# A change to a kernel

A Trainium2 kernel in raw Bass. Each change is traced through the code before it is run; then its result is given, and at the end why.

## The inputs

The reference program's inputs, by name, type and shape:

~~~text
x: float32 [8, 128, 128]
ctx_1024: float32 [8, 128, 128]
fside_BxSxS2_0: float32 [8, 128, 128]
mask_1x1xSxS2_ic1: int32 [1, 1, 128, 128]
mask_1x1xSxS2_ik0: int32 [1, 1, 128, 128]
L0_attn_gamma: float32 [128]
L0_attn_beta: float32 [128]
L0_attn_w_qkv: float32 [384, 128]
L0_xattn_Wk: float32 [128, 128]
L0_xattn_bk: float32 [128]
L0_xattn_Wv: float32 [128, 128]
L0_xattn_bv: float32 [128]
L0_xattn_Wo: float32 [128, 128]
L0_xattn_bo: float32 [128]
L0_xattn_gammas: float32 [16, 1, 1]
L0_ffn_w1: float32 [512, 128]
L0_ffn_b1: float32 [512]
L0_ffn_w2: float32 [128, 512]
L0_ffn_b2: float32 [128]
L1_attn_Wq: float32 [128, 1024]
L1_attn_Wk: float32 [128, 1024]
L1_attn_Wv: float32 [128, 1024]
L1_attn_W_pre_th: float32 [16, 16]
L1_attn_W_post_th: float32 [16, 16]
L1_attn_mem_k: float32 [16, 4, 64]
L1_attn_mem_v: float32 [16, 4, 64]
L1_attn_head_scale_params: float32 [1, 16, 1, 1]
L1_attn_Wg: float32 [128, 1024]
L1_attn_bg: float32 [1024]
L1_attn_Wo: float32 [1024, 128]
L1_xattn_Wq: float32 [128, 128]
L1_xattn_bq: float32 [128]
L1_xattn_Wk: float32 [128, 128]
L1_xattn_bk: float32 [128]
L1_xattn_Wv: float32 [128, 128]
L1_xattn_bv: float32 [128]
L1_xattn_Wo: float32 [128, 128]
L1_xattn_bo: float32 [128]
L1_ffn_attn_mask: bool [512, 512]
L1_ffn_Wg: float32 [128, 16]
L1_ffn_Wq: float32 [16, 128, 64]
L1_ffn_bq: float32 [16, 64]
L1_ffn_Wkv: float32 [16, 128, 128]
L1_ffn_bkv: float32 [16, 128]
L1_ffn_Wo: float32 [16, 64, 128]
L1_ffn_bo: float32 [128]
L1_ffn_ln_g: float32 [128]
L1_ffn_ln_b: float32 [128]
L2_attn_in_w: float32 [128, 512]
L2_attn_in_b: float32 [512]
L2_attn_conv_w: float32 [4, 1, 256]
L2_attn_conv_b: float32 [256]
L2_attn_A: float32 [256, 16]
L2_attn_Dp: float32 [256]
L2_attn_B_w: float32 [256, 16]
L2_attn_B_b: float32 [16]
L2_attn_C_w: float32 [256, 16]
L2_attn_C_b: float32 [16]
L2_attn_dt_w: float32 [256, 256]
L2_attn_dt_b: float32 [256]
L2_attn_out_w: float32 [256, 128]
L2_attn_out_b: float32 [128]
L2_xattn_w_q: float32 [128, 128]
L2_xattn_b_q: float32 [128]
L2_xattn_w_k: float32 [128, 128]
L2_xattn_b_k: float32 [128]
L2_xattn_w_v: float32 [128, 128]
L2_xattn_b_v: float32 [128]
L2_xattn_w_o: float32 [128, 128]
L2_xattn_b_o: float32 [128]
L2_ffn_w_gate: float32 [384, 128]
L2_ffn_w_up: float32 [384, 128]
L2_ffn_w_down: float32 [128, 384]
L3_attn_Wq: float32 [128, 128]
L3_attn_bq: float32 [128]
L3_attn_Wk: float32 [128, 128]
L3_attn_bk: float32 [128]
L3_attn_Wv: float32 [128, 128]
L3_attn_bv: float32 [128]
L3_attn_Wo: float32 [128, 128]
L3_attn_bo: float32 [128]
L3_xattn_Wq: float32 [128, 128]
L3_xattn_bq: float32 [128]
L3_xattn_Wk: float32 [128, 128]
L3_xattn_bk: float32 [128]
L3_xattn_Wv: float32 [128, 128]
L3_xattn_bv: float32 [128]
L3_xattn_Wo: float32 [128, 128]
L3_xattn_bo: float32 [128]
L3_xattn_prefix_k: float32 [16, 10, 8]
L3_xattn_prefix_v: float32 [16, 10, 8]
L3_ffn_Ws1: float32 [128, 64]
L3_ffn_Ws2: float32 [64, 128]
L3_ffn_W1: float32 [8, 128, 64]
L3_ffn_W2: float32 [8, 64, 128]
L3_ffn_Wr: float32 [128, 8]
~~~

## The kernel

This version passes the check below. Parts that the changes do not touch are left out, as marked.

~~~python
from contextlib import ExitStack
import numpy as np
import concourse.bass as bass
from concourse import mybir
F32, BF16, F16, F8, I32 = (mybir.dt.float32, mybir.dt.bfloat16, mybir.dt.float16,
                           mybir.dt.float8e4, mybir.dt.int32)
ALU = mybir.AluOpType
ACT = mybir.ActivationFunctionType
AX = mybir.AxisListType
LAYERS = 12
CLEAR_BEFORE = (2, 5, 8)
B, S, D = 8, 128, 128
H, DH = 16, 8
HH = 4
HALF = 8
# ... lines 16 to 28 left out
class Scope:
    sems = []
    def __init__(self, nc, name):
        self.nc, self.name, self.stack = nc, name, ExitStack()
# ... lines 33 to 36 left out
    def sb(self, name, shape, dt=F32):
        return self.stack.enter_context(self.nc.sbuf_tensor(f"{self.name}_{name}", shape, dt))
    def ps(self, name, shape, dt=F32):
        return self.stack.enter_context(self.nc.psum_tensor(f"{self.name}_{name}", shape, dt))
    def sem(self, name):
        sem = self.nc.alloc_semaphore(f"{self.name}_{name}")
        Scope.sems.append(sem)
        return sem
# ... lines 45 to 48 left out
def inverse_root(pool, cm, var, out, eps_set, out_set, count):
    n = out.shape[1]
    pool.tensor_tensor(out, var, cm.eps[:, 0:n], ALU.add).then_inc(eps_set, 1)
    pool.wait_ge(eps_set, count)
    pool.tensor_tensor(out, out, cm.minus_half[:, 0:n], ALU.pow).then_inc(out_set, 1)
# ... lines 54 to 57 left out
def bcast_last(ap, n):
    return ap.unsqueeze(2).broadcast_to([ap.shape[0], ap.shape[1], n])
# ... lines 60 to 82 left out
def offsets():
    at, spans, n = {}, {}, 0
    for seg, items in COLS.items():
        first = n
# ... lines 87 to 95 left out
class LayerNorm:
    def __init__(self, sc):
        self.r = sc.sb("ln_r", [128, D])
        self.stats = sc.sb("ln_stats", [128, 6])
        self.mv = sc.sb("ln_mv", [128, 2])
        self.rstd = sc.sb("ln_rstd", [128, 1])
        self.xn = sc.sb("ln_xn", [128, D])
        self.y_read = sc.sem("ln_y_read")
        self.step = sc.sem("ln_step")
        self.var_set = sc.sem("ln_var_set")
        self.eps_set = sc.sem("ln_eps_set")
        self.rstd_set = sc.sem("ln_rstd_set")
        self.xn_set = sc.sem("ln_xn_set")
        self.xT_mm = sc.sem("ln_xT_mm")
        self.xT_set = sc.sem("ln_xT_set")
        self.x_stored = sc.sem("ln_x_stored")
    def dve_stats(self, dve, nc, cm, y, b):
        after(dve, self.xn_set, b)
        nc.vector.tensor_tensor(self.r[:], y, cm.x[:, b, :], ALU.add).then_inc(self.y_read, 1)
        dve.wait_ge(self.y_read, b + 1)
        nc.vector.bn_stats(self.stats[:], self.r[:]).then_inc(self.step, 1)
        cm.stand_alone(dve)
        dve.wait_ge(self.step, b + 1)
        nc.vector.bn_aggr(self.mv[:], self.stats[:]).then_inc(self.var_set, 1)
    def dve_scale(self, dve, nc, cm, b):
        dve.wait_ge(self.rstd_set, b + 1)
        after(dve, self.xT_mm, b)
        after(dve, self.x_stored, b)
        nc.vector.tensor_scalar(self.xn[:], self.r[:], self.mv[:, 0:1], self.rstd[:], ALU.subtract,
                                ALU.mult).then_inc(self.xn_set, 1)
    def pe_transpose(self, nc, pe, cm, out, b):
        pe.wait_ge(self.xn_set, b + 1)
        after(pe, self.xT_set, b)
        nc.tensor.transpose(out, self.xn[:], cm.ident).then_inc(self.xT_mm, 1)
    def act_copy(self, act, nc, cm, out, b):
        act.wait_ge(self.xT_mm, b + 1)
        nc.scalar.activation(cm.xT[:, b, :], out, ACT.Copy).then_inc(self.xT_set, 1)
    def pool_store(self, pool, cm, b):
        pool.wait_ge(self.var_set, b + 1)
# ... lines 135 to 140 stand in the diff
        r = sc.sb("r", [128, B, D])
        stats, mv, rstd = sc.sb("stats", [128, B, 6]), sc.sb("mv", [128, B, 2]), sc.sb("rstd", [128, B])
        r_set, stats_set, mv_set, eps_set, rstd_set, xn_set, xT_mm, xT_set = (
            sc.sem(n) for n in ("r_set", "stats_set", "mv_set", "eps_set", "rstd_set", "xn_set", "xT_mm", "xT_set"))
        halves = [slice(0, PART), slice(PART, B)]
        with nc.Block() as block:
            @block.vector
            def _(dve):
                for n, half in enumerate(halves):
                    nc.vector.tensor_tensor(r[:, half, :], y[:, half, :], cm.x[:, half, :], ALU.add).then_inc(r_set, 1)
                    dve.wait_ge(r_set, n + 1)
                    for b in range(half.start, half.stop):
                        nc.vector.bn_stats(stats[:, b, :], r[:, b, :]).then_inc(stats_set, 1)
                    for b in range(half.start, half.stop):
                        dve.wait_ge(stats_set, b + 1)
                        nc.vector.bn_aggr(mv[:, b, :], stats[:, b, :]).then_inc(mv_set, 1)
                for n, half in enumerate(halves):
                    dve.wait_ge(rstd_set, n + 1)
                    for b in range(half.start, half.stop):
                        nc.vector.tensor_scalar(cm.x[:, b, :], r[:, b, :], mv[:, b, 0:1], rstd[:, b:b + 1],
                                                ALU.subtract, ALU.mult).then_inc(xn_set, 1)
            @block.gpsimd
            def _(pool):
                for n, half in enumerate(halves):
                    pool.wait_ge(mv_set, PART * (n + 1))
                    inverse_root(pool, cm, mv[:, half, 1], rstd[:, half], eps_set, rstd_set, n + 1)
            @block.tensor
            def _(pe):
                for b in range(B):
                    pe.wait_ge(xn_set, b + 1)
                    nc.tensor.transpose(nT_ps[:, b, :], cm.x[:, b, :], cm.ident).then_inc(xT_mm, 1)
            @block.scalar
            def _(act):
                for n, half in enumerate(halves):
                    act.wait_ge(xT_mm, PART * (n + 1))
                    nc.scalar.activation(cm.xT[:, half, :], nT_ps[:, half, :], ACT.Copy).then_inc(xT_set, 1)
def attention(nc, cm, name, kv="x", bias=False, mask=None, project=True, rope=False, prefix=False, src="x"):
    xT = cm.xnT if src == "xn" else cm.xT
    kvT = cm.ctxT if kv == "ctx" else xT
    scale = DH ** -0.5
    steps = 5 if prefix else 4
    w = lambda n: cm.col(f"{name}_{n}")
    with Scope(nc, name) as sc:
# ... lines 184 to 188 left out
        v_ps, y_ps, oT_ps, nT_ps = (row_bank[:, n * D:(n + 1) * D] for n in range(4))
# ... lines 190 to 228 left out
        with nc.Block() as block:
            @block.gpsimd
            def _(pool):
                for n in range(2):
                    pool.memset(v[n][:], 0.0).then_inc(zero_set, 1)
                for n in range(2):
                    pool.wait_ge(zero_set, n + 1)
                    pool.memset(v[n][:, :, DH:DH + 1], 1.0).then_inc(consts_set, 1)
                if project:
                    cm.need(pool, name)
                    pool.tensor_tensor(cm.x[:], cm.x[:], bcast_mid(w("bo"), B), ALU.add).then_inc(skip_set, 1)
                for b in range(B):
                    ln.pool_store(pool, cm, b)
            @block.tensor
            def _(pe):
# ... lines 244 to 256 left out
                def score(b):
                    pe.wait_ge(qk_set, b + 1)
                    after(pe, diff_set, 2 * b)
                    bank = lambda g: scores[:, g // 2, HH * (g % 2):HH * (g % 2) + HH, :]
# ... lines 261 to 515 left out
def distance_attention(nc, cm, name, kv="x", bias=False, mask=None, project=True, rope=False,
              prefix=False, distance=False, src="x"):
    xT = cm.xnT if src == "xn" else cm.xT
    kvT = cm.ctxT if kv == "ctx" else xT
    scale = DH ** -0.5
# ... lines 521 to 526 left out
        v_ps, y_ps = bankC[:, 0:D], bankC[:, D:2 * D]
        oT_ps, nT_ps = bankD[:, 0:D], bankD[:, D:2 * D]
# ... lines 529 to 571 left out
        oT_mm, oT_set, y_mm = sc.sem("oT_mm"), sc.sem("oT_set"), sc.sem("y_mm")
# ... lines 573 to 1012 left out
def quantized_ffn(nc, cm):
# ... lines 1014 to 1016 left out
    with Scope(nc, name) as sc:
        h_ps = [sc.ps(f"h_ps{n}", [128, 512]) for n in range(3)]
        y_ps, nT_ps, b2_ps = sc.ps("y_ps", [128, B, D]), sc.ps("nT_ps", [128, B, S]), sc.ps("b2_ps", [128, 512])
# ... lines 1020 to 1025 left out
        h_mm, h_set, y_mm, y_set = sc.sem("h_mm"), sc.sem("h_set"), sc.sem("y_mm"), sc.sem("y_set")
        with nc.Block() as block:
            @block.vector
            def _(dve):
# ... lines 1030 to 1042 left out
                for half in range(2):
                    part = slice(4 * half, 4 * half + 4)
# ... lines 1045 to 1068 left out
def expert_ffn(nc, cm):
    name = "l3f"
    UNITS = [(half, c) for half in range(2) for c in range(CH3 + 1)]
    with Scope(nc, name) as sc:
        h_ps = [sc.ps(f"h_ps{n}", [128, 512]) for n in range(2)]
        share_ps = [sc.ps(f"share_ps{n}", [128, 512]) for n in range(2)]
        y_ps, nT_ps = sc.ps("y_ps", [128, B, D]), sc.ps("nT_ps", [128, B, S])
# ... lines 1076 to 1087 left out
        with nc.Block() as block:
            @block.tensor
            def _(pe):
# ... lines 1091 to 1102 left out
                def spread(u):
                    half, c = UNITS[u]
                    n = routed(u)
                    if c < CH3:
                        if n >= 2:
                            pe.wait_ge(weighted, n - 1)
                        nc.tensor.matmul(share_ps[n % 2][:], sel[:, 2 * c:2 * c + 2, :].rearrange("p e f -> p (e f)"),
                                         shareT[:, half * 512:half * 512 + 512], start=True,
                                         stop=True).then_inc(spread_mm, 1)
# ... lines 1112 to 1134 left out
            def _(act):
                act.wait_ge(v, LESS_READY)
                nc.scalar.activation(ex[:], ex[:], ACT.Exp).then_inc(exp_set, 1)
                for u, (half, c) in enumerate(UNITS):
                    act.wait_ge(h_mm, u + 1)
                    out = h[rows(c), c, half * 512:half * 512 + 512]
                    nc.scalar.activation(out, h_ps[u % 2][rows(c), :], ACT.Relu).then_inc(relu_set, 1)
                    act.wait_ge(relu_set, u + 1)
                    nc.scalar.activation(out, out, ACT.Square).then_inc(h_set, 1)
            @block.vector
            def _(dve):
                done = [0]
                def step(ins):
                    done[0] += 1
                    ins.then_inc(v, 1)
                    dve.wait_ge(v, done[0])
# ... lines 1151 to 1158 left out
                step(nc.vector.tensor_tensor(ex[:, :, 0:EXPERTS], logit[:], bcast_last(top[:, :, 0], EXPERTS),
                                             ALU.subtract))
                step(nc.vector.tensor_tensor(ex[:, :, EXPERTS], top[:, :, 1], top[:, :, 0], ALU.subtract))
                assert done[0] == LESS_READY
                step(nc.vector.tensor_tensor(high[:], logit[:], bcast_last(top[:, :, 1], EXPERTS), ALU.is_ge))
                dve.wait_ge(exp_set, 1)
                step(nc.vector.tensor_scalar(den[:], ex[:, :, EXPERTS], 1.0, None, ALU.add))
                step(nc.vector.reciprocal(den[:], den[:]))
                step(nc.vector.tensor_tensor(whole[:], ex[:, :, 0:EXPERTS], bcast_last(den[:], EXPERTS), ALU.mult))
# ... lines 1168 to 1171 left out
                step(nc.vector.tensor_copy(shareT[:], nT_ps[0:EXPERTS, :, :].rearrange("p b t -> p (b t)")))
                for u, (half, c) in enumerate(UNITS):
# ... lines 1174 to 1178 left out
                        nc.vector.tensor_tensor(out, out, share_ps[n % 2][:], ALU.mult).then_inc(weighted, 1)
        residual_norm(nc, cm, f"{name}_ln", y_ps, nT_ps)
LESS_READY = 2 + B + 2
SHARES_READY = LESS_READY + 6
CH2 = 3
BLOCK, BLOCKS = 32, 3 * CH2 * 4
ROUND = 1.5 * 2.0 ** 23
# ... lines 1186 to 1303 stand in the diff
    name = "l2a"
    with Scope(nc, name) as sc:
        b_ps, c_ps = sc.ps("b_ps", [128, B * S]), sc.ps("c_ps", [128, B * S])
        acc_ps = [sc.ps(f"acc_ps{c}", [128, B * S]) for c in range(CH)]
        xz = sc.sb("xz", [128, CH, B, S + TAPS - 1])
        gate, conv, act_in = (sc.sb(n, [128, CH, B, S]) for n in ("gate", "conv", "act_in"))
# ... lines 1310 to 1320 left out
        zeroed, mm = sc.sem("zeroed"), sc.sem("mm")
# ... lines 1322 to 1325 left out
        flat = lambda z: z[:].rearrange("p c b t -> p (c b t)")
# ... lines 1327 to 1329 left out
        halves = (slice(0, SPAN), slice(SPAN, 2 * SPAN))
        bx_ps = lambda n: b_ps[:, halves[n % 2]]
        with nc.Block() as block:
            @block.gpsimd
            def _(pool):
                pool.memset(xz[:], 0.0).then_inc(zeroed, 1)
                pool.memset(decay[:], 0.0).then_inc(zeroed, 1)
            @block.tensor
            def _(pe):
                cm.need(pe, name)
                xs = cm.xT[:].rearrange("p b t -> p (b t)")
                for m in range(4):
                    for half in range(2):
                        cols = slice(half * 512, half * 512 + 512)
# ... lines 1344 to 1348 left out
                for m in range(CH):
                    for half in range(2):
                        cols = slice(half * 512, half * 512 + 512)
# ... lines 1352 to 1356 left out
                for half in range(2):
                    cols = slice(half * 512, half * 512 + 512)
# ... lines 1359 to 1405 left out
                for b in range(B):
                    y_ps = b_ps[:, b * D:(b + 1) * D]
# ... lines 1408 to 1413 left out
            def _(act):
# ... lines 1415 to 1442 left out
                def scale_ident(s):
                    after(act, bx_mm, 2 * CH * (s - 1))
                    for b in range(B):
                        last = nc.scalar.activation(diag[:, s % 2, b, :], cm.ident, ACT.Identity,
                                                    scale=bT[:, b, s:s + 1])
                    last.then_inc(diag_set, 1)
                def decays(s, c):
                    k = CH * s + c
                    after(act, hs_set, 2 * (k - 1))
                    nc.scalar.activation(decay[:, k % 2, :, 1:S], dt[:, c, :, 1:S], ACT.Exp,
                                         scale=cm.col("l2a_A")[:, c * ST + s:c * ST + s + 1]).then_inc(decay_set, 1)
# ... lines 1454 to 1470 left out
                def step(ins):
                    done[0] += 1
                    ins.then_inc(v, 1)
                    dve.wait_ge(v, done[0])
# ... lines 1475 to 1547 left out
        gb_ps, nT_ps = sc.ps("gb_ps", [128, 512]), sc.ps("nT_ps", [128, B, S])
        gb = sc.sb("gb", [128, 2, D])
        y = sc.sb("y", [128, B, D])
        stats, mv, rstd = sc.sb("stats", [128, B, 6]), sc.sb("mv", [128, B, 2]), sc.sb("rstd", [128, B])
        gb_mm, gb_set, stats_set, mv_set, eps_set, rstd_set, y_set = (
            sc.sem(n) for n in ("gb_mm", "gb_set", "stats_set", "mv_set", "eps_set", "rstd_set", "y_set"))
        with nc.Block() as block:
            @block.gpsimd
            def _(pool):
                cm.need(pool, "const")
                pool.wait_ge(mv_set, B)
                inverse_root(pool, cm, mv[:, :, 1], rstd[:], eps_set, rstd_set, 1)
            @block.tensor
            def _(pe):
                nc.tensor.matmul(gb_ps[:, 0:2 * D], cm.ones_row, cm.row("l1f_ln"), start=True,
                                 stop=True).then_inc(gb_mm, 1)
# ... lines 1564 to 1587 left out
TCH = H * E1 // 128
ROWS_K = 16
# ... lines 1590 to 1601 left out
def mixed_scores(nc, cm, scores_dram, v_all):
    with Scope(nc, "l1p") as sc:
# ... lines 1604 to 1609 left out
        norm = sc.sb("norm", [128, 2, H])
# ... lines 1611 to 1621 left out
        pair = lambda t, c: t[:, 2 * c:2 * c + 2, :].rearrange("p h e -> p (h e)")
        FILLS = ((0, 3), (3, 3), (6, 2))
        with nc.Block() as block:
            @block.sync
            def _(sp):
                for t, name, sem in ((wq, "l1a_wq", wq_in), (wk, "l1a_wk", wk_in), (wv, "l1a_wv", wv_in)):
                    sp.dma_start(t[:], cm.A[name]).then_inc(sem, 16)
                with sp.Fori(0, B) as b:
                    sp.wait_ge(dots_act, 3 * b + 3)
                    sp.wait_ge(dots_dve, 3 * b + 3)
                    sp.dma_start(scores_dram[b].rearrange("g i j -> i g j"), dots[:]).then_inc(stored, 16)
                sp.wait_ge(stored, 16 * B)
            @block.gpsimd
            def _(pool):
                cm.need(pool, "const")
                pool.wait_ge(mem_dve, 2)
                pool.tensor_tensor(mem_norm[:], mem_norm[:], cm.minus_half[0:32, 0:2], ALU.pow).then_inc(mem_inv, 1)
# ... lines 1639 to 1645 left out
            def _(pe):
                cm.need(pe, "l1a")
                def project(out, w, b):
                    for half in range(2):
                        cols = slice(half * 512, half * 512 + 512)
                        last = nc.tensor.matmul(out[:, cols], cm.xT[:, b, :], w[:, cols], start=True, stop=True)
                    return last
                for b in range(-1, B):
# ... lines 1654 to 1684 left out
                    for f, (c0, n) in enumerate(FILLS):
# ... lines 1686 to 1688 left out
                        for c in range(c0, c0 + n):
                            for odd in range(2):
                                part = slice(64 * odd, 64 * odd + 64)
# ... lines 1692 to 1720 left out
            def _(dve):
# ... lines 1722 to 1725 left out
                nc.vector.tensor_reduce(mem_norm[:], mem[:], AX.X, ALU.add).then_inc(clip_mem, 1)
# ... lines 1727 to 1729 left out
                nc.vector.tensor_tensor(mem[:], mk, bcast_last(mem_norm[:], E1), ALU.mult).then_inc(mem_dve, 2)
# ... lines 1731 to 1739 left out
                def iteration(b, nxt, cur):
# ... lines 1741 to 1744 left out
                    if nxt:
                        for n in range(2):
                            dve.wait_ge(sq_set, 2 * b + 3 + n)
                            after(dve, normed, 2 * b + 2)
                            nc.vector.tensor_reduce(norm[:, n, :], heads(squares[:, n, :]), AX.X,
                                                    ALU.add).then_inc(sum_set, 1)
                        dve.wait_ge(sum_set, 2 * b + 4)
                        nc.vector.tensor_scalar(norm[:], norm[:], 1e-24, None, ALU.max).then_inc(clip_set, 1)
# ... lines 1753 to 1755 left out
                    if nxt:
                        dve.wait_ge(length_set, b + 2)
                        nc.vector.reciprocal(norm[:], norm[:]).then_inc(inv_set, 1)
                        dve.wait_ge(inv_set, b + 2)
                        nc.vector.tensor_tensor(qn[:], heads(q_ps[:]), bcast_last(norm[:, 0, :], E1),
# ... lines 1761 to 1763 left out
                    if nxt:
                        nc.vector.tensor_tensor(kn[:], heads(k_ps[:]), bcast_last(norm[:, 1, :], E1),
                                                ALU.mult).then_inc(normed, 1)
                    if cur:
                        copy_dots(b, 2)
                steps(dve, iteration)
def block_width(k):
    return ROWS_K * (k + 1) + MEM
# ... lines 1772 to 1777 stand in the diff
        at_ps = [sc.ps(f"at_ps{n}", [128, 4, 128]) for n in range(2)]
        mem_ps = sc.ps("mem_ps", [128, 512])
        pre, post = sc.sb("pre", [128, 128]), sc.sb("post", [128, 128])
        score, weight = sc.sb("score", [128, 2, ROWS_K * J]), sc.sb("weight", [128, 2, ROWS_K * J])
        minus = sc.sb("minus", [128, ROWS_K * J])
# ... lines 1783 to 1788 stand in the diff
        (pad_set, mats_set, mix_mm, mix_set, causal_set, max_set, neg_set, exp_set, minus_set, kth,
         taken, bound_set, kept, recip_set, weights_set, at_mm, at_set, mem_mm, mem_set, mem_stored) = (sc.sem(n) for n in names)
        loaded_rows = [sc.sem(f"loaded_rows{k}") for k in range(BLOCKS_K)]
        def block_of(buf, k):
            w = block_width(k)
            return buf[:, 0:ROWS_K * w].rearrange("p (i j) -> p i j", i=ROWS_K)
# ... lines 1795 to 1797 left out
        with nc.Block() as block:
            @block.sync
            def _(sp):
                for k in ORDER_K:
                    r = slice(ROWS_K * k, ROWS_K * (k + 1))
                    sp.dma_start(rows[:, r, :], scores_dram.rearrange("b g i j -> (b g) i j")[:, r, :]) \
                        .then_inc(loaded_rows[k], 16)
                sp.wait_ge(mem_set, BLOCKS_K)
                sp.dma_start(mem_dram, mem_w[:]).then_inc(mem_stored, 16)
                sp.wait_ge(mem_stored, 16)
            @block.gpsimd
            def _(pool):
                for n, k in enumerate(ORDER_K):
# ... lines 1811 to 1815 left out
                    part = block_of(score[:, n % 2, :], k)[:, :, w - ROWS_K:]
                    pool.affine_select(out=part, in_=part, compare_op=ALU.is_ge, fill=LOWEST, base=0,
# ... lines 1818 to 1857 left out
            def _(act):
                def copy_mixed(n):
# ... lines 1860 to 1863 left out
                    for f in range(fills[n]):
                        u = filled[n] + f
                        act.wait_ge(mix_mm, u + 1)
                        nc.scalar.activation(score[:, n % 2, f * m * w:(f + 1) * m * w], mix_ps[u % 4][:, 0:m * w],
                                             ACT.Copy).then_inc(mix_set, 1)
# ... lines 1869 to 1877 left out
                def copy_again(n):
                    k = ORDER_K[n]
                    act.wait_ge(mem_mm, n + 1)
                    nc.scalar.activation(mem_w[:, :, ROWS_K * k:ROWS_K * (k + 1)],
                                         mem_ps[:, 0:MEM * ROWS_K].rearrange("p (m i) -> p m i", m=MEM),
                                         ACT.Copy).then_inc(mem_set, 1)
                    for f in range(ROWS_K // 4):
# ... lines 1885 to 1887 left out
                        nc.scalar.activation(rows[:, i:i + 4, 0:128], at_ps[u % 2][:], ACT.Copy).then_inc(at_set, 1)
# ... lines 1889 to 1894 left out
                    if n:
                        copy_again(n - 1)
            @block.vector
            def _(dve):
                cm.need(dve, "l1a")
                nc.vector.scalar_tensor_tensor(out=pre[:], in0=cm.col("l1a_pre"), scalar=QK_SCALE,
# ... lines 1901 to 1906 stand in the diff
                    k = ORDER_K[n]
                    dve.wait_ge(causal_set, n + 1)
                    if n >= 2:
                        dve.wait_ge(exp_set, n - 1)
                    nc.vector.tensor_reduce(neg_max[:, n % 2, :], block_of(score[:, n % 2, :], k), AX.X,
                                            ALU.max).then_inc(max_set, 1)
# ... lines 1913 to 1916 left out
                for n, k in enumerate(ORDER_K):
# ... lines 1918 to 1971 left out
def mixed_output(nc, cm, mem_dram, rows, v_all):
    with Scope(nc, "l1o") as sc:
        o_ps = [sc.ps(f"o_ps{n}", [128, 1024]) for n in range(2)]
        g_ps = sc.ps("g_ps", [128, 1024])
        y_ps, nT_ps = sc.ps("y_ps", [128, 512]), sc.ps("nT_ps", [128, 512])
# ... lines 1977 to 1980 left out
        gate, og = sc.sb("gate", [128, TCH, S]), sc.sb("og", [128, TCH, S])
        names = ("w_in", "mem_in", "wo_set", "g_mm", "g_add", "g_set", "o_mm", "og_set", "y_mm")
        (w_in, mem_in, wo_set, g_mm, g_add, g_set, o_mm, og_set, y_mm) = (sc.sem(n) for n in names)
        flat = lambda z: z[:].rearrange("p c t -> p (c t)")
# ... lines 1985 to 1987 left out
            def _(sp):
                for t, name in ((wg, "l1a_wg"), (wo, "l1a_wo"), (mem_v, "l1a_mv")):
                    sp.dma_start(t[:], cm.A[name]).then_inc(w_in, 16)
                sp.dma_start(mem_w[:], mem_dram.rearrange("(b h) m i -> (h m) b i", b=B)).then_inc(mem_in, 16)
            @block.gpsimd
            def _(pool):
                with pool.Fori(0, B) as b:
                    ln.pool_store(pool, cm, b)
# ... lines 1996 to 2039 left out
            def _(act):
                for b in range(B):
                    act.wait_ge(g_add, b + 1)
                    nc.scalar.activation(flat(gate), flat(gate), ACT.Sigmoid).then_inc(g_set, 1)
                    if b >= 2:
                        ln.act_copy(act, nc, cm, nT_ps[:, 0:D], b - 2)
                for p in (B - 2, B - 1):
                    ln.act_copy(act, nc, cm, nT_ps[:, 0:D], p)
# ... lines 2048 to 2073 left out
        stats, mv = sc.sb("stats", [128, B, 6]), sc.sb("mv", [128, B, 2])
        rstd, xh = sc.sb("rstd", [128, B]), sc.sb("xh", [128, B, D])
        xhT = sc.ps("xhT", [128, B // 2, 512])
        stats_set, mv_set, eps_set, rstd_set = (sc.sem(n) for n in ("stats_set", "mv_set", "eps_set", "rstd_set"))
# ... lines 2078 to 2080 left out
            def _(sp):
                load(sp)
# ... lines 2083 to 2096 left out
            def _(pool):
                cm.need(pool, "const")
                pool.wait_ge(mv_set, B)
                inverse_root(pool, cm, mv[:, :, 1], rstd[:], eps_set, rstd_set, 1)
            @block.tensor
            def _(pe):
                cm.need(pe, "const")
                for b in range(B):
                    pe.wait_ge(xh_set, b + 1)
                    nc.tensor.transpose(xhT[:, b // 2, b % 2 * S:(b % 2 + 1) * S], xh[:, b, :],
                                        cm.ident).then_inc(xhT_mm, 1)
            @block.scalar
            def _(act):
                cm.need(act, "l0a")
                for b in range(0, B, 2):
                    act.wait_ge(xhT_mm, b + 2)
                    nc.scalar.activation(cm.xnT[:, b:b + 2, :], xhT[:, b // 2, 0:2 * S], ACT.Identity,
                                         scale=cm.col("l0a_gamma"), bias=cm.col("l0a_beta")).then_inc(xnT_set, 1)
def program(nc, A, out):
    at, spans, n_cols, rows, n_rows = offsets()
    with ExitStack() as ctx:
        sb = lambda name, shape, dt=F32: ctx.enter_context(nc.sbuf_tensor(name, shape, dt))
        sem = lambda name: ctx.enter_context(nc.semaphore(name))
        cm = Common()
        cm.A = A
        pack, row_pack = sb("pack", [128, n_cols]), sb("row_pack", [1, n_rows])
        cm.x, cm.xT, ctxT = (sb(n, [128, B, S]) for n in ("x_tok", "xT", "ctxT"))
# ... lines 2124 to 2127 left out
        cm.ctxT, cm.pdiff, cm.ident_bf = ctxT, pdiff[:], ident_bf
        cm.col = lambda name: pack[:, at[name][0]:at[name][0] + at[name][1]]
        cm.row = lambda name: row_pack[:, rows[name][0]:rows[name][0] + rows[name][1]]
        cm.ident, cm.minus_half, cm.eps = cm.col("ident"), cm.col("minus_half"), cm.col("eps")
        cm.gammas = cm.col("gammas")
        cm.ones_row = cm.row("ones")
        cm.masks = {"causal": mask_f[:, 0, :], "ic1": mask_f[:, 1, :], "ik0": mask_f[:, 2, :]}
        cm.x_loaded, out_stored, masks_set = sem("x_loaded"), sem("out_stored"), sem("masks_set")
        masks_loaded, rows_loaded = sem("masks_loaded"), sem("rows_loaded")
        ctx_loaded, pdiff_loaded = sem("ctx_loaded"), sem("pdiff_loaded")
        cm.ctx_loaded, cm.pdiff_loaded = ctx_loaded, pdiff_loaded
        loaded = {seg: sem(f"loaded_{seg}") for seg in spans}
        def need(eng, seg):
            eng.wait_ge(loaded[seg], 16)
        def stand_alone(eng):
            eng.wait_ge(cm.x_loaded, 16)
        cm.need, cm.stand_alone = need, stand_alone
# ... lines 2145 to 2199 left out
            def _(sp):
                sp.dma_start(out.rearrange("b t d -> t b d"), cm.x[:]).then_inc(out_stored, 16)
                sp.wait_ge(out_stored, 16)
# ... lines 2203 to 2245 left out
    for half in range(2):
# ... lines 2247 to 2312 left out
~~~

## The check

Each version is built for the chip and then run in the instruction-level simulator with its race detector on. The run must end, and the outputs must be finite and agree with the reference within bounds. A version can fail by a data race, a semaphore race, a deadlock, NaN or inf, wrong values, a read of memory that it has not written, or a refusal by the build. The simulator fills memory that was never written with NaN and refuses most reads of bytes that still belong to an earlier tile.

## Change 1, to the kernel above

~~~diff
--- before.py
+++ after.py
@@ -135,6 +135,49 @@
         inverse_root(pool, cm, self.mv[:, 1:2], self.rstd[:], self.eps_set, self.rstd_set, b + 1)
         pool.wait_ge(self.xn_set, b + 1)
         pool.tensor_copy(cm.x[:, b, :], self.xn[:]).then_inc(self.x_stored, 1)
+class GroupNorm:
+    SIZE = 2
+    def __init__(self, sc):
+        self.r = sc.sb("gn_r", [128, B, D])
+        self.stats, self.mv = sc.sb("gn_stats", [128, B, 6]), sc.sb("gn_mv", [128, B, 2])
+        self.rstd = sc.sb("gn_rstd", [128, B])
+        self.r_set, self.stats_set, self.mv_set, self.eps_set, self.rstd_set, self.xn_set, self.xT_mm, self.xT_set = (
+            sc.sem(f"gn_{n}") for n in ("r_set", "stats_set", "mv_set", "eps_set", "rstd_set", "xn_set", "xT_mm",
+                                        "xT_set"))
+    def span(self, g):
+        return slice(g * self.SIZE, (g + 1) * self.SIZE)
+    def dve_stats(self, nc, dve, cm, y, g):
+        part = self.span(g)
+        nc.vector.tensor_tensor(self.r[:, part, :], y, cm.x[:, part, :], ALU.add).then_inc(self.r_set, 1)
+        dve.wait_ge(self.r_set, g + 1)
+        for b in range(part.start, part.stop):
+            nc.vector.bn_stats(self.stats[:, b, :], self.r[:, b, :]).then_inc(self.stats_set, 1)
+        for b in range(part.start, part.stop):
+            dve.wait_ge(self.stats_set, b + 1)
+            nc.vector.bn_aggr(self.mv[:, b, :], self.stats[:, b, :]).then_inc(self.mv_set, 1)
+    def pool_root(self, pool, cm, g):
+        part = self.span(g)
+        pool.wait_ge(self.mv_set, part.stop)
+        inverse_root(pool, cm, self.mv[:, part, 1], self.rstd[:, part], self.eps_set, self.rstd_set, g + 1)
+    def dve_scale(self, nc, dve, cm, g):
+        part = self.span(g)
+        dve.wait_ge(self.rstd_set, g + 1)
+        for b in range(part.start, part.stop):
+            nc.vector.tensor_scalar(cm.x[:, b, :], self.r[:, b, :], self.mv[:, b, 0:1], self.rstd[:, b:b + 1],
+                                    ALU.subtract, ALU.mult).then_inc(self.xn_set, 1)
+    def pe_transpose(self, nc, pe, cm, nT, g):
+        part = self.span(g)
+        if g > 1:
+            pe.wait_ge(self.xT_set, g - 1)
+        for n, b in enumerate(range(part.start, part.stop)):
+            pe.wait_ge(self.xn_set, b + 1)
+            mm = nc.tensor.transpose(nT[:, n, :], cm.x[:, b, :], cm.ident)
+        mm.then_inc(self.xT_mm, 1)
+    def act_copy(self, nc, act, cm, nT, g):
+        part = self.span(g)
+        act.wait_ge(self.xT_mm, g + 1)
+        nc.scalar.activation(cm.xT[:, part, :], nT, ACT.Copy).then_inc(self.xT_set, 1)
+GROUPS = B // GroupNorm.SIZE
 def residual_norm(nc, cm, name, y, nT_ps):
     PART = B // 2
     with Scope(nc, name) as sc:
@@ -1186,118 +1229,201 @@
 N = B * S
 def gated_ffn(nc, cm):
     name = "l2f"
+    HALF = N // 2
     with Scope(nc, name) as sc:
         proj_ps = sc.ps("proj_ps", [128, 2 * CH2, 512])
-        small_ps = sc.ps("small_ps", [128, 512])
-        y_ps, nT_ps = (proj_ps[:, n:n + 2, :].rearrange("p n (b d) -> p (n b) d", d=D) for n in (0, 2))
-        w, wr = sc.sb("w", [128, BLOCKS, BLOCK]), sc.sb("wr", [128, BLOCKS, BLOCK])
-        wmax, ws, wi = sc.sb("wmax", [128, BLOCKS]), sc.sb("ws", [128, BLOCKS]), sc.sb("wi", [128, BLOCKS])
+        max_ps = sc.ps("max_ps", [128, 512])
+        bank = lambda n: proj_ps[:, n, 0:GroupNorm.SIZE * D].rearrange("p (b d) -> p b d", d=D)
+        y_ps, nT_ps = [bank(g) for g in range(GROUPS)], [bank(GROUPS + g % 2) for g in range(GROUPS)]
         wT = sc.sb("wT", [128, 3 * CH2, 128])
         xq = sc.sb("xq", [128, N])
         up, gate, sig = (sc.sb(n, [128, CH2, N]) for n in ("up", "gate", "sig"))
-        cmax, gmax = sc.sb("cmax", [128, 1]), sc.sb("gmax", [1, 1])
-        pair, pairs = sc.sb("pair", [1, 2]), sc.sb("pairs", [128, 2])
-        v, a, t = sc.sem("v"), sc.sem("a"), sc.sem("t")
-        wT_mm, wT_set, proj_mm, proj_set = (sc.sem(n) for n in ("wT_mm", "wT_set", "proj_mm", "proj_set"))
-        w_flat = w[:].rearrange("p n k -> p (n k)")
+        part_max = sc.sb("part_max", [128, 5, 2 * CH2])
+        col_max, all_max = sc.sb("col_max", [128, 5]), sc.sb("all_max", [128, 5])
+        scale, inv = sc.sb("scale", [128, 5]), sc.sb("inv", [128, 5])
+        gate_step, last_inv = sc.sb("gate_step", [128, 1]), sc.sb("last_inv", [128, 1])
+        norm = GroupNorm(sc)
+        v, col_set, all_mm = sc.sem("v"), sc.sem("col_set"), sc.sem("all_mm")
+        wT_mm, wT_set, xq_set = sc.sem("wT_mm"), sc.sem("wT_set"), sc.sem("xq_set")
+        gate_mm, up_mm, gate_copied, up_copied = (sc.sem(n) for n in ("gate_mm", "up_mm", "gate_copied", "up_copied"))
+        gate_read, up_read = sc.sem("gate_read"), sc.sem("up_read")
+        gate_q, sig_set, inv_set, up_q = (sc.sem(n) for n in ("gate_q", "sig_set", "inv_set", "up_q"))
+        up_round = sc.sem("up_round")
+        last_q, y_mm = sc.sem("last_q"), sc.sem("y_mm")
+        X, GATE, UP, PROD, LAST = range(5)
+        cols = lambda h: slice(h * HALF, (h + 1) * HALF)
+        group = lambda g: slice(g * GroupNorm.SIZE * S, (g + 1) * GroupNorm.SIZE * S)
+        w_flat = cm.col("l2f_w")
         with nc.Block() as block:
             @block.vector
             def _(dve):
-                cm.need(dve, name)
                 done = [0]
                 def step(ins):
                     done[0] += 1
                     ins.then_inc(v, 1)
+                def settle():
                     dve.wait_ge(v, done[0])
-                def quantize(flat, n):
-                    step(nc.vector.tensor_reduce(cmax[:], flat, AX.X, ALU.max, apply_absolute_value=True))
-                    dve.wait_ge(t, 2 * n + 1)
-                    step(nc.vector.tensor_reduce(gmax[:], small_ps[0:1, 0:128], AX.X, ALU.max))
-                    step(nc.vector.tensor_scalar(pair[:, 0:1], gmax[:], 1.0 / 32767.0, 1e-12, ALU.mult, ALU.max))
-                    step(nc.vector.reciprocal(pair[:, 1:2], pair[:, 0:1]))
-                    dve.wait_ge(t, 2 * n + 2)
-                    step(nc.vector.tensor_copy(pairs[:], small_ps[:, 128:130]))
-                    step(nc.vector.tensor_scalar(flat, flat, pairs[:, 1:2], ROUND, ALU.mult, ALU.add))
-                    step(nc.vector.tensor_scalar(flat, flat, -ROUND, -32768.0, ALU.add, ALU.max))
-                    step(nc.vector.tensor_scalar(flat, flat, 32767.0, pairs[:, 0:1], ALU.min, ALU.mult))
-                step(nc.vector.tensor_reduce(wmax[:], cm.col("l2f_w").rearrange("p (n k) -> p n k", k=BLOCK),
-                                             AX.X, ALU.max, apply_absolute_value=True))
-                step(nc.vector.tensor_scalar(ws[:], wmax[:], 1.0 / 7.0, 1e-12, ALU.mult, ALU.max))
-                step(nc.vector.reciprocal(wi[:], ws[:]))
-                step(nc.vector.tensor_tensor(wr[:], cm.col("l2f_w").rearrange("p (n k) -> p n k", k=BLOCK),
-                                             bcast_last(wi[:], BLOCK), ALU.mult))
-                step(nc.vector.tensor_scalar(wr[:], wr[:], ROUND, -ROUND, ALU.add, ALU.add))
-                step(nc.vector.tensor_scalar(wr[:], wr[:], -8.0, 7.0, ALU.max, ALU.min))
-                nc.vector.tensor_tensor(w[:], wr[:], bcast_last(ws[:], BLOCK), ALU.mult).then_inc(wT_set, 1)
+                def fold(n, k):
+                    settle()
+                    nc.vector.tensor_reduce(col_max[:, n:n + 1], part_max[:, n, 0:k], AX.X, ALU.max).then_inc(col_set, 1)
+                def scales(n, order):
+                    dve.wait_ge(all_mm, order)
+                    step(nc.vector.tensor_reduce(all_max[:, n:n + 1], max_ps[:, 0:128], AX.X, ALU.max))
+                    settle()
+                    step(nc.vector.tensor_scalar(scale[:, n:n + 1], all_max[:, n:n + 1],
+                                                 gate_step[:] if n == LAST else 1.0 / 32767.0, 1e-12, ALU.mult, ALU.max))
+                    settle()
+                    nc.vector.reciprocal(inv[:, n:n + 1], scale[:, n:n + 1]).then_inc(inv_set, 1)
+                    dve.wait_ge(inv_set, order)
                 xs = cm.xT[:].rearrange("p b t -> p (b t)")
-                step(nc.vector.tensor_copy(xq[:], xs))
-                quantize(xq[:], 0)
-                for half in range(2):
-                    dve.wait_ge(proj_mm, half + 1)
-                    nc.vector.tensor_copy(up[:, :, half * 512:half * 512 + 512],
-                                          proj_ps[:, 0:CH2, :]).then_inc(proj_set, 1)
-                dve.wait_ge(proj_set, 4)
-                flat = lambda z: z[:].rearrange("p c t -> p (c t)")
-                quantize(flat(gate), 1)
-                dve.wait_ge(a, 1)
-                step(nc.vector.tensor_scalar(flat(sig), flat(sig), 65536.0, ROUND, ALU.mult, ALU.add))
-                step(nc.vector.tensor_scalar(flat(sig), flat(sig), -ROUND, 0.0, ALU.add, ALU.max))
-                step(nc.vector.tensor_scalar(flat(sig), flat(sig), 65535.0, 1.0 / 65536.0, ALU.min, ALU.mult))
-                step(nc.vector.tensor_tensor(flat(gate), flat(gate), flat(sig), ALU.mult))
-                quantize(flat(gate), 2)
-                quantize(flat(up), 3)
-                step(nc.vector.tensor_tensor(flat(gate), flat(gate), flat(up), ALU.mult))
-                quantize(flat(gate), 4)
+                nc.vector.tensor_reduce(col_max[:, X:X + 1], xs, AX.X, ALU.max,
+                                        apply_absolute_value=True).then_inc(col_set, 1)
+                scales(X, 1)
+                for h in range(2):
+                    step(nc.vector.tensor_scalar(xq[:, cols(h)], xs[:, cols(h)], inv[:, X:X + 1], ROUND, ALU.mult, ALU.add))
+                    settle()
+                    nc.vector.tensor_scalar(xq[:, cols(h)], xq[:, cols(h)], -ROUND, scale[:, X:X + 1], ALU.add,
+                                            ALU.mult).then_inc(xq_set, 1)
+                for h in range(2):
+                    dve.wait_ge(gate_mm, h + 1)
+                    for k in range(CH2 * h, CH2 * h + CH2):
+                        nc.vector.tensor_reduce(part_max[:, GATE, k:k + 1], proj_ps[:, k, :], AX.X, ALU.max,
+                                                apply_absolute_value=True).then_inc(gate_read, 1)
+                dve.wait_ge(gate_read, 2 * CH2)
+                fold(GATE, 2 * CH2)
+                scales(GATE, 2)
+                for c in range(CH2):
+                    dve.wait_ge(gate_copied, CH2 + c + 1)
+                    step(nc.vector.tensor_scalar(gate[:, c, :], gate[:, c, :], inv[:, GATE:GATE + 1], ROUND, ALU.mult, ALU.add))
+                    settle()
+                    nc.vector.tensor_scalar(gate[:, c, :], gate[:, c, :], -ROUND, scale[:, GATE:GATE + 1], ALU.add,
+                                            ALU.mult).then_inc(gate_q, 1)
+                for h in range(2):
+                    dve.wait_ge(up_mm, h + 1)
+                    for k in range(CH2 * h, CH2 * h + CH2):
+                        nc.vector.tensor_reduce(part_max[:, UP, k:k + 1], proj_ps[:, k, :], AX.X, ALU.max,
+                                                apply_absolute_value=True).then_inc(up_read, 1)
+                dve.wait_ge(up_read, 2 * CH2)
+                fold(UP, 2 * CH2)
+                for c in range(CH2):
+                    dve.wait_ge(sig_set, c + 1)
+                    step(nc.vector.tensor_scalar(sig[:, c, :], sig[:, c, :], 65536.0, ROUND, ALU.mult, ALU.add))
+                    if c == 0:
+                        scales(UP, 3)
+                    settle()
+                    step(nc.vector.tensor_scalar(sig[:, c, :], sig[:, c, :], ROUND + 65535.0, -ROUND, ALU.min, ALU.add))
+                    settle()
+                    dve.wait_ge(gate_q, c + 1)
+                    step(nc.vector.scalar_tensor_tensor(out=gate[:, c, :], in0=sig[:, c, :], scalar=1.0 / 65536.0,
+                                                        in1=gate[:, c, :], op0=ALU.mult, op1=ALU.mult))
+                    settle()
+                    step(nc.vector.tensor_reduce(part_max[:, PROD, c:c + 1], gate[:, c, :], AX.X, ALU.max,
+                                                 apply_absolute_value=True))
+                fold(PROD, CH2)
+                scales(PROD, 4)
+                for c in range(CH2):
+                    step(nc.vector.tensor_scalar(gate[:, c, :], gate[:, c, :], inv[:, PROD:PROD + 1], ROUND, ALU.mult, ALU.add))
+                    if c == 0:
+                        step(nc.vector.tensor_scalar(gate_step[:], scale[:, PROD:PROD + 1], 1.0 / 32767.0, None, ALU.mult))
+                    dve.wait_ge(up_q, c + 1)
+                    settle()
+                    step(nc.vector.scalar_tensor_tensor(out=gate[:, c, :], in0=gate[:, c, :], scalar=-ROUND,
+                                                        in1=up[:, c, :], op0=ALU.add, op1=ALU.mult))
+                    settle()
+                    step(nc.vector.tensor_reduce(part_max[:, LAST, c:c + 1], gate[:, c, :], AX.X, ALU.max,
+                                                 apply_absolute_value=True))
+                fold(LAST, CH2)
+                scales(LAST, 5)
+                step(nc.vector.tensor_tensor(last_inv[:], inv[:, LAST:LAST + 1], scale[:, PROD:PROD + 1], ALU.mult))
+                settle()
+                for g in range(GROUPS):
+                    step(nc.vector.tensor_scalar(gate[:, :, group(g)], gate[:, :, group(g)], last_inv[:], ROUND, ALU.mult,
+                                                 ALU.add))
+                    settle()
+                    nc.vector.tensor_scalar(gate[:, :, group(g)], gate[:, :, group(g)], -ROUND, scale[:, LAST:LAST + 1],
+                                            ALU.add, ALU.mult).then_inc(last_q, 1)
+                for g in range(GROUPS):
+                    dve.wait_ge(y_mm, g + 1)
+                    norm.dve_stats(nc, dve, cm, y_ps[g], g)
+                    if g:
+                        norm.dve_scale(nc, dve, cm, g - 1)
+                norm.dve_scale(nc, dve, cm, GROUPS - 1)
             @block.scalar
             def _(act):
                 for c in range(3):
                     act.wait_ge(wT_mm, c + 1)
                     nc.scalar.activation(wT[:, CH2 * c:CH2 * c + CH2, :], proj_ps[:, c, 0:CH2 * 128],
                                          ACT.Copy).then_inc(wT_set, 1)
-                for half in range(2):
-                    act.wait_ge(proj_mm, half + 1)
-                    nc.scalar.activation(gate[:, :, half * 512:half * 512 + 512],
-                                         proj_ps[:, CH2:2 * CH2, :], ACT.Copy).then_inc(proj_set, 1)
-                act.wait_ge(v, GATE_QUANTIZED)
-                nc.scalar.activation(sig[:], gate[:], ACT.Sigmoid).then_inc(a, 1)
+                for h in range(2):
+                    for c in range(CH2):
+                        act.wait_ge(gate_read, CH2 * h + c + 1)
+                        nc.scalar.activation(gate[:, c, cols(h)], proj_ps[:, CH2 * h + c, :],
+                                             ACT.Copy).then_inc(gate_copied, 1)
+                for h in range(2):
+                    for c in range(CH2):
+                        act.wait_ge(up_read, CH2 * h + c + 1)
+                        nc.scalar.activation(up[:, c, cols(h)], proj_ps[:, CH2 * h + c, :],
+                                             ACT.Copy).then_inc(up_copied, 1)
+                for c in range(CH2):
+                    act.wait_ge(gate_q, c + 1)
+                    nc.scalar.activation(sig[:, c, :], gate[:, c, :], ACT.Sigmoid).then_inc(sig_set, 1)
+                for g in range(GROUPS):
+                    norm.act_copy(nc, act, cm, nT_ps[g], g)
+            @block.gpsimd
+            def _(pool):
+                pool.wait_ge(inv_set, 3)
+                pool.wait_ge(up_copied, 2 * CH2)
+                for c in range(CH2):
+                    pool.tensor_scalar(up[:, c, :], up[:, c, :], inv[:, UP:UP + 1], ROUND, ALU.mult,
+                                       ALU.add).then_inc(up_round, 1)
+                    pool.wait_ge(up_round, c + 1)
+                    pool.tensor_scalar(up[:, c, :], up[:, c, :], -ROUND, scale[:, UP:UP + 1], ALU.add,
+                                       ALU.mult).then_inc(up_q, 1)
+                for g in range(GROUPS):
+                    norm.pool_root(pool, cm, g)
             @block.tensor
             def _(pe):
-                cm.need(pe, "const")
-                def spread(n, first):
-                    pe.wait_ge(v, first)
-                    nc.tensor.transpose(small_ps[0:1, 0:128], cmax[:], cm.ident).then_inc(t, 1)
-                    pe.wait_ge(v, first + 3)
-                    nc.tensor.matmul(small_ps[:, 128:130], cm.ones_row, pair[:], start=True, stop=True).then_inc(t, 1)
-                pe.wait_ge(wT_set, 1)
+                def spread(n, order):
+                    pe.wait_ge(col_set, order)
+                    nc.tensor.matmul(max_ps[:, 0:128], col_max[:, n:n + 1].broadcast_to([128, 128]), cm.ident,
+                                     start=True, stop=True).then_inc(all_mm, 1)
                 for c in range(3):
                     for k in range(CH2):
                         mm = nc.tensor.transpose(proj_ps[:, c, k * 128:(k + 1) * 128],
                                                  w_flat[:, (CH2 * c + k) * 128:(CH2 * c + k + 1) * 128], cm.ident)
                     mm.then_inc(wT_mm, 1)
-                spread(0, W_STEPS + 2)
-                pe.wait_ge(v, W_STEPS + 1 + Q_STEPS)
-                pe.wait_ge(wT_set, 4)
-                for half in range(2):
-                    if half:
-                        pe.wait_ge(proj_set, 2)
-                    for c in range(2 * CH2):
-                        mm = nc.tensor.matmul(proj_ps[:, c, :], wT[:, c, :], xq[:, half * 512:half * 512 + 512],
+                    if c == 0:
+                        spread(X, 1)
+                pe.wait_ge(wT_set, 3)
+                for h in range(2):
+                    pe.wait_ge(xq_set, h + 1)
+                    for c in range(CH2):
+                        mm = nc.tensor.matmul(proj_ps[:, CH2 * h + c, :], wT[:, CH2 + c, :], xq[:, cols(h)],
                                               start=True, stop=True)
-                    mm.then_inc(proj_mm, 1)
-                first = W_STEPS + 1 + Q_STEPS
-                for n, between in ((1, 0), (2, 4), (3, 0), (4, 1)):
-                    first += between
-                    spread(n, first + 1)
-                    first += Q_STEPS
-                pe.wait_ge(v, first)
-                for b in range(B):
+                    mm.then_inc(gate_mm, 1)
+                spread(GATE, 2)
+                for h in range(2):
+                    pe.wait_ge(gate_copied, CH2 * h + CH2)
                     for c in range(CH2):
-                        nc.tensor.matmul(y_ps[:, b, :], gate[:, c, b * S:(b + 1) * S], wT[:, 2 * CH2 + c, :],
-                                         start=c == 0, stop=c == CH2 - 1)
-        residual_norm(nc, cm, f"{name}_ln", y_ps, nT_ps)
-W_STEPS = 6
-Q_STEPS = 8
-GATE_QUANTIZED = W_STEPS + 1 + 2 * Q_STEPS
+                        mm = nc.tensor.matmul(proj_ps[:, CH2 * h + c, :], wT[:, c, :], xq[:, cols(h)],
+                                              start=True, stop=True)
+                    mm.then_inc(up_mm, 1)
+                spread(UP, 3)
+                spread(PROD, 4)
+                spread(LAST, 5)
+                pe.wait_ge(up_copied, 2 * CH2)
+                for g in range(GROUPS):
+                    pe.wait_ge(last_q, g + 1)
+                    for n in range(GroupNorm.SIZE):
+                        b = g * GroupNorm.SIZE + n
+                        for c in range(CH2):
+                            mm = nc.tensor.matmul(y_ps[g][:, n, :], gate[:, c, b * S:(b + 1) * S], wT[:, 2 * CH2 + c, :],
+                                                  start=c == 0, stop=c == CH2 - 1)
+                    mm.then_inc(y_mm, 1)
+                    if g > 1:
+                        norm.pe_transpose(nc, pe, cm, nT_ps[g - 2], g - 2)
+                for g in range(GROUPS - 2, GROUPS):
+                    norm.pe_transpose(nc, pe, cm, nT_ps[g], g)
 DI, CH, ST = 256, 2, 16
 TAPS = 4
 def state_space(nc, cm):
@@ -1772,6 +1898,27 @@
 def mix_rows(k):
     n = 512 // block_width(k)
     return max(m for m in (1, 2, 4, 8, 16) if m <= n)
+class GatedWeights:
+    def __init__(self, sc):
+        self.wmax, self.ws, self.wi = sc.sb("gw_max", [128, BLOCKS]), sc.sb("gw_s", [128, BLOCKS]), sc.sb("gw_i", [128, BLOCKS])
+        self.step = sc.sem("gw_step")
+    def dve_quantize(self, nc, dve, cm):
+        cm.need(dve, "l2f")
+        w = cm.col("l2f_w").rearrange("p (n k) -> p n k", k=BLOCK)
+        nc.vector.tensor_reduce(self.wmax[:], w, AX.X, ALU.max, apply_absolute_value=True).then_inc(self.step, 1)
+        dve.wait_ge(self.step, 1)
+        nc.vector.tensor_scalar(self.ws[:], self.wmax[:], 1.0 / 7.0, 1e-12, ALU.mult, ALU.max).then_inc(self.step, 1)
+        dve.wait_ge(self.step, 2)
+        nc.vector.reciprocal(self.wi[:], self.ws[:]).then_inc(self.step, 1)
+        dve.wait_ge(self.step, 3)
+        nc.vector.tensor_tensor(w, w, bcast_last(self.wi[:], BLOCK), ALU.mult).then_inc(self.step, 1)
+        dve.wait_ge(self.step, 4)
+        nc.vector.tensor_scalar(w, w, ROUND, -ROUND, ALU.add, ALU.add).then_inc(self.step, 1)
+        dve.wait_ge(self.step, 5)
+        nc.vector.tensor_scalar(w, w, -8.0, 7.0, ALU.max, ALU.min).then_inc(self.step, 1)
+        dve.wait_ge(self.step, 6)
+        nc.vector.tensor_tensor(w, w, bcast_last(self.ws[:], BLOCK), ALU.mult).then_inc(self.step, 1)
+        dve.wait_ge(self.step, 7)
 def mixed_weights(nc, cm, scores_dram, mem_dram, rows):
     with Scope(nc, "l1w") as sc:
         mix_ps = [sc.ps(f"mix_ps{n}", [128, 512]) for n in range(4)]
@@ -1783,6 +1930,7 @@
         low = sc.sb("low", [128, ROWS_K, 8])
         neg_max, total = sc.sb("neg_max", [128, 2, ROWS_K]), sc.sb("total", [128, 2, ROWS_K])
         mem_w = sc.sb("mem_w", [128, MEM, S])
+        gated = GatedWeights(sc)
         names = ("pad_set", "mats_set", "mix_mm", "mix_set", "causal_set", "max_set", "neg_set",
                  "exp_set", "minus_set", "kth", "taken", "bound_set", "kept", "recip_set", "weights_set", "at_mm", "at_set", "mem_mm",
                  "mem_set", "mem_stored")
@@ -1901,6 +2049,7 @@
                                                in1=cm.col("same_batch"), op0=ALU.mult, op1=ALU.mult).then_inc(mats_set, 1)
                 nc.vector.tensor_tensor(post[:], cm.col("l1a_post"), cm.col("same_batch"), ALU.mult) \
                     .then_inc(mats_set, 2)
+                gated.dve_quantize(nc, dve, cm)
                 n_kth = n_kept = n_taken = n_minus = n_bound = 0
                 round_found, round_taken = {}, {}
                 def maximum(n):
~~~

### Trace

1. Hunks in order.
   - `GroupNorm` adds `gn_r`, `gn_stats`, `gn_mv`, `gn_rstd`, eight semaphores, and four groups of two batches.
   - `gated_ffn` drops `w`, `wr`, `small_ps`, the PE and DVE `need` calls and `residual_norm`. It adds `max_ps`, `part_max`, `[128, 5]` scale tables, new semaphores, a Pool stream and grouped norms on `proj_ps` banks.
   - `GatedWeights` quantizes `l2f_w` in place. `mixed_weights` allocates it, then calls it on DVE after `pre` and `post`.

2. Weights. CH2=3, BLOCKS=36, and 36*32=1152=9*128, so the rearranged view and `w_flat` cover the same nine blocks. `dve_quantize` waits `loaded[l2f]`, then step values 1 to 7 separate every producer from its consumer: max, `ws`, `wi`, product, round, clamp, rescale. The in-place operands coincide exactly. The old formula used the same operations in the same order. The final wait is 7 and there are seven increments.

3. Can the early `cm.need(dve, "l2f")` wait for a load issued only later? A `load(sp)` call stands in the early norm block, but its body is left out. No printed line issues that load after l1, so no fault can be taken from it. The removed PE wait on `l2f` data is replaced by the earlier DVE wait and the end of that block. PE already waits `const` in the early `xnT` block.

4. Space. `gated` adds 3*36*4=432 bytes per partition. In `l2f`, `w` and `wr` free 9216 bytes while `gn_r` adds 4096, plus small tables. PSUM is 6 banks plus one, so 7 of 8. Semaphores in l2f: 7 plus the norm's 8 become 27, and `gw_step` adds one. Thirteen more names could matter against the 256 on the core, of which some are reserved, but the allocation total and the release lines are left out.

5. Maxima. `spread` multiplies stationary `col_max[:, n:n+1].broadcast_to([128, 128])` by the identity. Output [m, j] is the sum over k of col_max[k]*ident[k, j], which is col_max[j] on every partition m. Reducing 128 columns gives the global maximum everywhere. The step-0 operand keeps its partitions in dim 0 and the free dimension is 128, so its addressing is sound.

6. Can `max_ps` be overwritten under a reader? Orders X, GATE, UP, PROD, LAST are 1 to 5 in `col_set`, `all_mm` and `inv_set`. `scales(X, 1)` reads it and settles. The next matmul needs `col_set` 2, posted later by `fold(GATE)`. The UP fold is `col_set` 3 and its `scales(UP, 3)` runs inside the first sigmoid trip, before `fold(PROD)` posts 4. No overlap remains.

7. Transposes of the weights fill banks 0, 1, 2. ACT reads bank c after `wT_mm` c+1, while PE writes bank c+1. Gate matmuls wait `wT_set` 3 and `xq_set` h+1. h=0 writes banks 0..2 and h=1 banks 3..5, with `wT` 3..5, the gate weights as before. Up takes `wT` 0..2.

8. PSUM collisions between DVE and ACT. DVE reduces bank k and posts `gate_read` k+1; ACT copies bank k after waiting `gate_read` k+1. Bank 0 waits 1, bank 3 waits 4, bank 5 waits 6. PE overwrites banks 0..2 with up only after `gate_copied` 3, and 3..5 after 6, which carries the DVE reads too. The up pass repeats this with `up_read` and `up_copied`; the y matmuls wait `up_copied` 6.

9. Gate quantization waits `gate_copied` 4, 5, 6. ScalarE is strict FIFO, so chunk c of both halves is covered. ACT computes `sig` after `gate_q` c+1, and DVE rewrites `gate[:, c]` only after `sig_set` c+1, so the sigmoid's read is finished. DVE's own reads of gate are covered by its `gate_q` wait.

10. Is a same-engine dependency unsettled? In `scales`, `all_max`, `scale` and `inv` each have a wait before use. On c=0 of the PROD loop, `gate_step` is issued, then `settle()` covers it. `part_max` entries are settled in `fold`; the gate and up ones have `gate_read` and `up_read` 6. `last_inv` is settled before the group loop. In the sigmoid loop `settle()` precedes the min step on every trip. These close.

11. Pool. It waits `inv_set` 3, after UP's scale and reciprocal, and `up_copied` 6. `up_round` is 1, 2, 3 between its two in-place steps. DVE uses `up[:, c]` after `up_q` c+1. Pool touches only SBUF. Later DVE writes go to other columns of `inv` and `scale`.

12. Could the waits form a ring? DVE at `scales(UP, 3)` needs PE at `spread(UP, 3)`, which needs up matmuls and `gate_copied` 6, all earlier. ACT reaches sigmoid after `up_read` 6, which DVE posts before `sig_set`. Pool needs nothing from PROD. No ring appears.

13. Values. Dropping the 16-bit clamps is safe: the scale is at least max/32767, so the quotient is about 32767 at most. ROUND+65535=12648447 is below 2^24, hence exact. The product keeps gate as integer q, so LAST's maximum lacks scale_PROD; `gate_step` = scale_PROD/32767 restores it in the scale and `last_inv` = inv_LAST*scale_PROD in the quotient. The dequantized result matches the old one, save for rounding ties.

14. Group norm. y banks are 0..3; each pair of batches fills 256 columns. One batch's three-matmul group closes before the next starts in that bank, so `first_mm` hurts no open sum. PE at g=2 needs `xn_set` 2, from `dve_scale(0)`, after `dve_stats(1)` on `y_mm` 2, already posted. At g=3 it needs `dve_scale(1)`, which follows `dve_stats(2)` on `y_mm` 3. The tail transposes 2 and 3.

15. Norm banks: 4, 5, 4, 5. Group 2 waits `xT_set` 1 and group 3 waits 2, so the old copy is read. Pool waits `mv_set` 2, 4, 6, 8, with `eps_set` and `rstd_set` g+1. `dve_scale` writes `cm.x` after `r_set` closed its read. `cm.xT` is overwritten after all quantizer reads, through `last_q` and `y_mm`.

16. Weighing. No printed line shows a fault. The riskiest new access is PE reusing `proj_ps` while DVE and ACT drain it; `pe.wait_ge(gate_copied, CH2 * h + CH2)` and ACT's `gate_read` waits close it. What remains is unseen: the issue point of the `l2f` load and the semaphore count. The forecast is a pass.

Verdict before the run: it passes the check (chance of passing: 85 in 100).

### Result

The version passed the check. It also gave the right result on a Trainium2 chip.

## Why change 1 passed

A near version failed with a data race:

~~~text
PsumBankConflict: PSUM bank conflict (core 0): DVE READ(l2f_proj_ps) and the earlier PE WRITE(l2f_proj_ps) both use PSUM bank 0, partitions 0-31, and nothing orders them: the earlier instruction is PE instruction #2882 and engine DVE is only synchronized with PE instructions through #2876.
Prior Instruction I-9806 :  PE Matmult out=[dt.float32@l2f_proj_ps_set+384:[[3072, 128], [1, 128]]] in=[dt.float32@l2f_wT_set+1024:[[1152, 128], [1, 128]], dt.float32@l2f_gate_set+2432:[[3072, 128], [1, 128]]] start_tensor_calc=False stop_tensor_calc=True tile_size=(128, 128) tile_position=(0, 0)  update:S[l2f_y_mm]++1
[cut]
~~~

From that version to this one:

~~~diff
--- before.py
+++ after.py
@@ -149,5 +149,5 @@
     def dve_stats(self, nc, dve, cm, y, g):
         part = self.span(g)
-        nc.vector.tensor_tensor(self.r[:, part, :], y[:, part, :], cm.x[:, part, :], ALU.add).then_inc(self.r_set, 1)
+        nc.vector.tensor_tensor(self.r[:, part, :], y, cm.x[:, part, :], ALU.add).then_inc(self.r_set, 1)
         dve.wait_ge(self.r_set, g + 1)
         for b in range(part.start, part.stop):
@@ -168,12 +168,14 @@
     def pe_transpose(self, nc, pe, cm, nT, g):
         part = self.span(g)
-        for b in range(part.start, part.stop):
+        if g > 1:
+            pe.wait_ge(self.xT_set, g - 1)
+        for n, b in enumerate(range(part.start, part.stop)):
             pe.wait_ge(self.xn_set, b + 1)
-            mm = nc.tensor.transpose(nT[:, b, :], cm.x[:, b, :], cm.ident)
+            mm = nc.tensor.transpose(nT[:, n, :], cm.x[:, b, :], cm.ident)
         mm.then_inc(self.xT_mm, 1)
     def act_copy(self, nc, act, cm, nT, g):
         part = self.span(g)
         act.wait_ge(self.xT_mm, g + 1)
-        nc.scalar.activation(cm.xT[:, part, :], nT[:, part, :], ACT.Copy).then_inc(self.xT_set, 1)
+        nc.scalar.activation(cm.xT[:, part, :], nT, ACT.Copy).then_inc(self.xT_set, 1)
 GROUPS = B // GroupNorm.SIZE
 def residual_norm(nc, cm, name, y, nT_ps):
@@ -1232,5 +1234,6 @@
         proj_ps = sc.ps("proj_ps", [128, 2 * CH2, 512])
         max_ps = sc.ps("max_ps", [128, 512])
-        y_ps, nT_ps = (proj_ps[:, n:n + 2, :].rearrange("p n (b d) -> p (n b) d", d=D) for n in (0, 2))
+        bank = lambda n: proj_ps[:, n, 0:GroupNorm.SIZE * D].rearrange("p (b d) -> p b d", d=D)
+        y_ps, nT_ps = [bank(g) for g in range(GROUPS)], [bank(GROUPS + g % 2) for g in range(GROUPS)]
         wT = sc.sb("wT", [128, 3 * CH2, 128])
         xq = sc.sb("xq", [128, N])
@@ -1342,5 +1345,5 @@
                 for g in range(GROUPS):
                     dve.wait_ge(y_mm, g + 1)
-                    norm.dve_stats(nc, dve, cm, y_ps, g)
+                    norm.dve_stats(nc, dve, cm, y_ps[g], g)
                     if g:
                         norm.dve_scale(nc, dve, cm, g - 1)
@@ -1366,5 +1369,5 @@
                     nc.scalar.activation(sig[:, c, :], gate[:, c, :], ACT.Sigmoid).then_inc(sig_set, 1)
                 for g in range(GROUPS):
-                    norm.act_copy(nc, act, cm, nT_ps, g)
+                    norm.act_copy(nc, act, cm, nT_ps[g], g)
             @block.gpsimd
             def _(pool):
@@ -1412,13 +1415,14 @@
                 for g in range(GROUPS):
                     pe.wait_ge(last_q, g + 1)
-                    for b in range(g * GroupNorm.SIZE, (g + 1) * GroupNorm.SIZE):
+                    for n in range(GroupNorm.SIZE):
+                        b = g * GroupNorm.SIZE + n
                         for c in range(CH2):
-                            mm = nc.tensor.matmul(y_ps[:, b, :], gate[:, c, b * S:(b + 1) * S], wT[:, 2 * CH2 + c, :],
+                            mm = nc.tensor.matmul(y_ps[g][:, n, :], gate[:, c, b * S:(b + 1) * S], wT[:, 2 * CH2 + c, :],
                                                   start=c == 0, stop=c == CH2 - 1)
                     mm.then_inc(y_mm, 1)
                     if g > 1:
-                        norm.pe_transpose(nc, pe, cm, nT_ps, g - 2)
+                        norm.pe_transpose(nc, pe, cm, nT_ps[g - 2], g - 2)
                 for g in range(GROUPS - 2, GROUPS):
-                    norm.pe_transpose(nc, pe, cm, nT_ps, g)
+                    norm.pe_transpose(nc, pe, cm, nT_ps[g], g)
 DI, CH, ST = 256, 2, 16
 TAPS = 4
~~~

The easiest place to break is the overlapped tail. DVE leaves `dve.wait_ge(y_mm, g + 1)` and adds group g while PE already runs the matmuls of group g+1, for which `last_q` may long be posted. No semaphore holds PE back. What keeps it right is `y_ps` built as `[bank(g) for g in range(GROUPS)]`: groups 0 to 3 sit in banks 0 to 3, so read and write never share one.

In the near version `proj_ps[:, n:n + 2, :]` packed eight batches into two banks, four per bank. Its message fits exactly: the write at `l2f_proj_ps_set+384` is batch 3, and gate offset 2432 = 2*1024 + 384 is c=2, batch 3. That is the last matmul of group 1, in bank 0. DVE was synchronized through #2876, and #2882 is six matmuls (two batches by three chunks) later. The reader is likely the group 0 add in `dve_stats`, which had waited only for `y_mm` 1.

The `nT` copies had the same shape of risk. Alternating banks 4 and 5, with `pe.wait_ge(self.xT_set, g - 1)` before reuse, closes it.

The deciding rule, from the message and the Trainium skill's page "PSUM — Partial Sum Buffer": different engines must be ordered per bank and quadrant, even on disjoint columns. The near version on a chip: not run.

The trace in hindsight. The forecast was right. Steps 14 and 15 hold the deciding facts: y banks 0..3, and transpose banks 4, 5, 4, 5 with `xT_set` waits 1 and 2. Step 14, however, tests the banks only for open accumulation sums and for wait order. It does not ask whether DVE reads group g while PE writes group g+1, which is what failed nearby. Step 16 names the earlier gate and up drain as riskiest; its waits do close that, but the tail was the narrower place. Step 3 left the issue point of the `l2f` load open and step 4 the semaphore total, both on left-out lines. The passing run settles both for the checker, and the chip run gave the right result.

To carry over. When a block-wide PSUM stage is split into groups that overlap across engines, map each group to its banks. Check that the group being read and the group being written never share a bank and quadrant, or that a wait separates them, disjoint columns notwithstanding.
